# A change to a kernel

A Trainium2 kernel in raw Bass. Each change is traced through the code before it is run; then its result is given, and at the end why.

## The inputs

From the reference program:

~~~python
kernel_name = 'mk_prb_d1_jaxref_r8_8cc22e'
~~~

The reference program's inputs, by name, type and shape:

~~~text
L0_attn_x: float32 [32, 256, 128]
L0_attn_Wq: float32 [128, 128]
L0_attn_Wk: float32 [128, 128]
L0_attn_Wv: float32 [128, 256]
L0_attn_Wg: float32 [128, 256]
L0_attn_Wgk: float32 [128, 4]
L0_attn_bgk: float32 [4]
L0_attn_Wo: float32 [256, 128]
L0_attn_gnorm_w: float32 [64]
L0_ffn_gate_w: float32 [128, 8]
L0_ffn_w1: float32 [8, 128, 512]
L0_ffn_b1: float32 [8, 512]
L0_ffn_w2: float32 [8, 512, 128]
L0_ffn_b2: float32 [8, 128]
~~~

## The kernel

This version passes the check below. Parts that the changes do not touch are left out, as marked.

~~~python
from contextlib import ExitStack
import concourse.bass as bass
from concourse import mybir
ALU = mybir.AluOpType
ACT = mybir.ActivationFunctionType
AX = mybir.AxisListType
F32 = mybir.dt.float32
BF16 = mybir.dt.bfloat16
I32 = mybir.dt.int32
F32R = mybir.dt.float32r
P = 128
LN_EPS = 1e-5
RMS_EPS = 1e-5
GATE_NORM = 16.0
MASKED = -1e30
def turn(i, j, d, n):
    return i + (j + d) // n, (j + d) % n
class Chain:
    def __init__(self, eng, sem, per_step):
        self.eng, self.sem, self.per_step = eng, sem, per_step
    def begin(self, step):
        self.base, self.n = step * self.per_step, 0
    def up(self, ins):
        ins.then_inc(self.sem, 1)
        self.n += 1
    def wait(self):
        self.eng.wait_ge(self.sem, self.base + self.n)
    def end(self):
        assert self.n == self.per_step
def build_layer(nc, x, Wq, Wk, Wv, Wg, Wgk, bgk, Wo, gnorm_w, gate_w, w1, b1, w2, b2, out):
    SEQS, SEQ, D = x.shape
    TOKENS = SEQS * SEQ
    TILES = TOKENS // P
    H = Wgk.shape[1]
    DK = Wq.shape[1] // H
    DV = Wv.shape[1] // H
    HV = H * DV
    EXP, _, FF = w1.shape
    FC = FF // P
    NL = EXP + H
    assert D == P and H * DK == P and SEQ == 2 * P and HV == 2 * P and FF == 4 * P
    GT = 4
    GROUPS = TILES // GT
    R = 6
    BLOCKS = -(-(TILES + EXP - 1) // R) * R
    XW = D + 2
    BR = BLOCKS // (GROUPS // 2)
    WB = FF + FC + D
    TE = TILES * EXP
    TH = TILES * H
    KC = TE // P
    BAND = (2 * KC - 1) * P
# ... lines 53 to 56 left out
    sorted_dram = nc.dram_tensor("sorted_rows", [BLOCKS * P, XW], F32).ap()
    xt_dram = nc.dram_tensor("xn_transposed", [GROUPS, P, GT * P], F32).ap()
    gc_dram = nc.dram_tensor("decay_rows", [TH, P], F32).ap()
    with ExitStack() as ctx:
        def sb(name, shape, dt=F32):
            return ctx.enter_context(nc.sbuf_tensor(name, shape, dt))
        def ps(name, shape):
            return ctx.enter_context(nc.psum_tensor(name, shape, F32))
        def sem(name):
            return ctx.enter_context(nc.semaphore(name))
# ... lines 67 to 69 left out
        before = sb("before", [P, P], BF16)
# ... lines 71 to 134 left out
        be = sb("be", [P, BLOCKS], I32)
# ... lines 136 to 139 left out
        E = [sb(f"E{j}", [P, 2, H * P]) for j in range(2)]
# ... lines 141 to 156 left out
        on = sb("on", [P, 2, HV])
# ... lines 158 to 176 left out
        w_loaded = sem("w_loaded")
# ... lines 178 to 200 left out
        dve_late = sem("dve_late")
        wo_scaled = sem("wo_scaled")
        sort_cleared = sem("sort_cleared")
        xn_rows_ready = sem("xn_rows_ready")
        rows_ready = sem("rows_ready")
        placed = [sem(f"placed{j}") for j in range(2)]
# ... lines 207 to 223 left out
        dve_comb = sem("dve_comb")
        p_ready = sem("p_ready")
        kd_ready = sem("kd_ready")
        dve_on = sem("dve_on")
        s_copied = sem("s_copied")
        gate_ready = sem("gate_ready")
        res_ready = sem("res_ready")
# ... lines 231 to 241 left out
        STATS_N = 9
        W_LOADS = 1 + EXP * (1 + FC)
        COMB_N, ON_N, Y_N = 5, 2, 2
        LAST = SEQS - 1
        block = ctx.enter_context(nc.Block())
        @block.sync
        def _(sp):
            def load_x(i, q):
                if not (isinstance(i, int) and i == 0):
                    sp.wait_ge(x_loaded[q], i * 16)
                g = i * 4 + q
                sp.dma_start(x_all[:, bass.ds(g * GT, GT), :], x_t[:, bass.ds(g * GT, GT), :]).then_inc(x_loaded[q], 16)
            def store_xt(i, q):
                g = i * 4 + q
                sp.wait_ge(xts_ready, g + 1)
                sp.dma_start(xt_dram[bass.ds(g, 1), :, :].rearrange("a p n -> p (a n)"), xts[q % 2][:]).then_inc(xt_stored[q % 2], 16)
            def norm_step(i, q):
                if not (isinstance(i, int) and i + 1 >= GROUPS // 4):
                    load_x(i + 1, q)
                if not (isinstance(i, int) and i * 4 + q < 1):
                    store_xt(*turn(i, q, -1, 4))
# ... lines 263 to 270 left out
            def clear(a):
                sp.dma_start(cleared[:, a, :], blank[:].rearrange("p n c -> p (n c)")).then_inc(sort_cleared, 16)
            sp.wait_ge(blank_made, 2)
            for q in range(4):
                norm_step(GROUPS // 4 - 1, q)
                clear(q)
            store_xt(GROUPS // 4 - 1, 3)
            def load_xt(i, j):
                sp.dma_start(xT[j][:], xt_dram[bass.ds(i, 1), :, j * SEQ:(j + 1) * SEQ].rearrange("a p n -> p (a n)")).then_inc(xT_loaded[j], 16)
            for q in range(2):
                sp.wait_ge(xt_stored[q], GROUPS // 2 * 16)
            for j in range(2):
                load_xt(0, j)
            for a in range(4, BLOCKS // BR):
                clear(a)
            sp.wait_ge(act_route, 3)
            sp.dma_start(gc_dram.rearrange("(a p) t -> p a t", p=P), gcT[:]).then_inc(gc_stored, 16)
            sp.wait_ge(gc_stored, 16)
            def load_gc(i, j):
                s = i * 2 + j
                sp.dma_start(gcB[j][:].rearrange("p h t -> p (h t)"),
                             gc_dram[bass.ds(s * 2 * H, 2 * H), :].rearrange("r t -> (r t)").partition_broadcast(P)).then_inc(gcB_loaded[j], 16)
            def store_res(i, j):
                s = i * 2 + j
                sp.wait_ge(res_ready, s + 1)
                sp.dma_start(out_t[:, bass.ds(s * 2, 2), :], res[j][:]).then_inc(res_stored[j], 16)
            for j in range(2):
                load_gc(0, j)
            def step(i, j):
                s = i * 2 + j
                sp.wait_ge(k0_ready, s + 1)
                load_xt(i + 1, j)
                sp.wait_ge(e_ready, s + 1)
                load_gc(i + 1, j)
            for j in range(2):
                step(0, j)
            sp.dma_start(w1b[:, :, FF + FC:WB], b2.partition_broadcast(P)).then_inc(w_loaded, 16)
            with sp.Fori(1, 1 + EXP // 2) as i:
                for j in range(2):
                    step(i, j)
                    store_res(i - 1, j)
                    e = bass.ds((i - 1) * 2 + j, 1)
                    sp.dma_start(w1b[:, e, 0:FF], w1[e, :, :].rearrange("e d f -> d e f")).then_inc(w_loaded, 16)
                    for c in range(FC):
                        sp.dma_start(w2_sb[:, e, c, :], w2[e, c * P:(c + 1) * P, :].rearrange("e f d -> f e d")).then_inc(w_loaded, 16)
            with sp.Fori(1 + EXP // 2, SEQS // 2 - 1) as i:
                for j in range(2):
                    step(i, j)
                    store_res(i - 1, j)
            for j in range(2):
                store_res(SEQS // 2 - 2, j)
            for j in range(2):
                sp.wait_ge(placed[j], SEQS // 2 * 32)
            for j in range(2):
                store_res(SEQS // 2 - 1, j)
            def load_block(i, j):
                b = i * R + j
                if not (isinstance(i, int) and i == 0):
                    sp.wait_ge(dve_y, (b - R + 1) * Y_N)
                sp.dma_start(xg[j][:], sorted_dram[bass.ds(b * P, P), :]).then_inc(xg_loaded[j], 16)
            for j in range(R):
                load_block(0, j)
            with sp.Fori(1, BLOCKS // R) as i:
                for j in range(R):
                    load_block(i, j)
            for j in range(2):
                sp.wait_ge(res_stored[j], SEQS // 2 * 16)
        @block.gpsimd
        def _(pool):
            c = [0]
            def const(ins):
                ins.then_inc(pool_consts, 1)
                c[0] += 1
            nc.gpsimd.memset(neg_half[:], -0.5).then_inc(first_consts, 1)
            nc.gpsimd.memset(ident[:], 1.0).then_inc(first_consts, 1)
            pool.wait_ge(first_consts, 2)
            nc.gpsimd.affine_select(out=ident[:], in_=ident[:], pattern=[[1, P]], compare_op=ALU.is_equal,
                                    fill=0.0, base=0, channel_multiplier=-1).then_inc(first_consts, 1)
# ... lines 349 to 353 left out
            def rstd_step(i, q):
                g = i * 4 + q
                pool.wait_ge(dve_stats, (g + 1) * STATS_N)
                nc.gpsimd.tensor_tensor(rstd[:, bass.ds(g * GT, GT)], vpe[q][:], neg_half[:, 0:GT], ALU.pow).then_inc(rstd_ready, 1)
            rstd_step(0, 0)
            pool.wait_ge(pool_consts, c[0])
            const(nc.gpsimd.affine_select(out=upto[:], in_=upto[:], pattern=[[1, P]], compare_op=ALU.is_ge,
                                          fill=0.0, base=0, channel_multiplier=-1))
# ... lines 362 to 371 left out
            for h in range(H):
                pool.wait_ge(pool_consts, c[0])
                const(nc.gpsimd.memset(headmask[h * DK:(h + 1) * DK, h * DV:(h + 1) * DV], 1.0))
            pool.wait_ge(pool_consts, c[0])
            rstd_step(0, 3)
            const(nc.gpsimd.memset(qb[:], 0.0))
            nc.gpsimd.memset(blank[:], 0.0).then_inc(blank_made, 1)
            pool.wait_ge(blank_made, 1)
            nc.gpsimd.memset(blank[:, :, D + 1:D + 2], float(TOKENS)).then_inc(blank_made, 1)
            pool.wait_ge(first_band, 1)
            const(nc.gpsimd.affine_select(out=band[:], in_=band[:], pattern=[[1, BAND]], compare_op=ALU.is_ge,
                                          fill=0.0, base=-(KC - 1) * P - 1, channel_multiplier=-1))
            assert c[0] == POOL_CONSTS
            with pool.Fori(1, GROUPS // 4) as i:
                for q in range(4):
                    rstd_step(i, q)
            def dec(i, j):
                s = i * 2 + j
                pool.wait_ge(gcB_loaded[j], (i + 1) * 16)
                nc.gpsimd.tensor_tensor(gcB[j][:], gcB[j][:],
                                        gc[:, bass.ds(s * 2, 2), :].rearrange("p k h -> p (k h)").unsqueeze(2).to_broadcast([P, 2 * H, P]),
                                        ALU.subtract).then_inc(pool_dec, 1)
                pool.wait_ge(pool_dec, s * 2 + 1)
                pool.sem_inc(tick, 1)
                nc.gpsimd.affine_select(out=gcB[j][:], in_=gcB[j][:], pattern=[[0, 2 * H], [1, P]], compare_op=ALU.is_ge,
                                        fill=MASKED, base=0, channel_multiplier=-1).then_inc(pool_dec, 1)
            def rms_step(i, j):
                s = i * 2 + j
                pool.wait_ge(dve_comb, (s + 1) * COMB_N)
                nc.gpsimd.tensor_tensor(rms[:], msn[:], neg_half[:, 0:2 * H], ALU.pow).then_inc(rms_ready, 1)
            def place_rows(i, j):
                s = i * 2 + j
                pool.wait_ge(rows_ready, (s + 1) * 2)
                pool.sem_inc(tick, 1)
                for k in range(2):
                    nc.gpsimd.indirect_dma_start(out=sorted_dram, out_offset=bass.IndirectOffsetOnAxis(ap=pos_s[j][:, k:k + 1], axis=0),
                                                 in_=rows[j][:, k, :], in_offset=None).then_inc(placed[j], 16)
            def step(i, j):
                pool.wait_ge(dve_on, (i * 2 + j - 1) * ON_N)
                rms_step(*turn(i, j, -1, 2))
                dec(*turn(i, j, 1, 2))
                place_rows(i, j)
            pool.wait_ge(dve_route, ROUTE["gc"])
            dec(0, 0)
            dec(0, 1)
            rms_step(0, 0)
            dec(1, 0)
            pool.wait_ge(sort_cleared, BLOCKS // BR * 16)
            for j in range(2):
                place_rows(0, j)
            with pool.Fori(1, SEQS // 2 - 1) as i:
                for j in range(2):
                    step(i, j)
            last = SEQS // 2 - 1
            pool.wait_ge(dve_on, (LAST - 2) * ON_N)
            rms_step(last - 1, 1)
            dec(last, 1)
            place_rows(last, 0)
            pool.wait_ge(dve_on, (LAST - 1) * ON_N)
            rms_step(last, 0)
            place_rows(last, 1)
            pool.wait_ge(dve_on, LAST * ON_N)
            rms_step(last, 1)
            def scatter(i, j):
                b = i * R + j
                pool.wait_ge(dve_y, (b + 1) * Y_N)
                pool.wait_ge(sidx_ready, b + 1)
                pool.sem_inc(tick, 1)
                nc.gpsimd.indirect_dma_start(out=out_rows, out_offset=bass.IndirectOffsetOnAxis(ap=sidx[j][:], axis=0),
                                             in_=yw[j][:], in_offset=None, bounds_check=TOKENS - 1, oob_is_err=False,
                                             compute_op=ALU.add).then_inc(scattered[j], 16)
            for j in range(2):
                pool.wait_ge(res_stored[j], SEQS // 2 * 16)
            for j in range(R):
                scatter(0, j)
            with pool.Fori(1, BLOCKS // R) as i:
                for j in range(R):
                    scatter(i, j)
            for j in range(R):
                pool.wait_ge(scattered[j], BLOCKS // R * 16)
        @block.tensor
        def _(pe):
            def transposes(i, q):
                g = i * 4 + q
                pe.wait_ge(xn_ready, g + 1)
                if not (isinstance(i, int) and g < 2):
                    pe.wait_ge(xts_ready, g - 1)
                for k in range(GT):
                    last = nc.tensor.transpose(psA[:, q % 2, k * P:(k + 1) * P], xn[q][:, k, :], ident[:])
                last.then_inc(xt_ps_ready, 1)
            def logits(i, q):
                g = i * 4 + q
                pe.wait_ge(xts_ready, g + 1)
                for k in range(GT):
                    last = nc.tensor.matmul(ps_logits[:, bass.ds(g * GT + k, 1), 0:NL].rearrange("p a n -> p (a n)"), xts[q % 2][:, k * P:(k + 1) * P], wr_sb[:], start=True, stop=True)
                last.then_inc(lg_ready, 1)
            pe.wait_ge(first_consts, 3)
# ... lines 469 to 474 left out
            with pe.Fori(1, GROUPS // 4) as i:
                for q in range(4):
                    logits(*turn(i, q, -2, 4))
                    transposes(i, q)
            logits(GROUPS // 4 - 1, 2)
# ... lines 480 to 500 left out
            def proj(i, j):
# ... lines 502 to 512 left out
                if not first:
                    pe.wait_ge(v_copied, s)
                    pe.wait_ge(gate_ready, s)
                for k in range(2):
                    for n, (xp, wp) in enumerate(parts):
                        last = nc.tensor.matmul(psVG[:, k, :], xp[:, k * P:(k + 1) * P], wp[:, 2 * P:], start=(n == 0), stop=(n == 2))
                last.then_inc(vg_ready, 1)
            def scores(i, j):
                s = i * 2 + j
                pe.wait_ge(qk_copied, s + 1)
                if not (isinstance(i, int) and s == 0):
                    pe.wait_ge(p_ready, s * 2)
                for k in range(2):
                    nc.tensor.matmul(psA[:, k, :], kT[:, k * P:(k + 1) * P], qb[:, k, :, :].rearrange("p h t -> p (h t)"),
                                     start=True, stop=True).then_inc(a_ready, 1)
                if not (isinstance(i, int) and s == 0):
                    pe.wait_ge(dve_comb, (s - 1) * COMB_N + 1)
                nc.tensor.matmul(psKS[:, 0:P], xT[j][:, 0:P], wk_sb[:], start=True, stop=True).then_inc(k0_ready, 1)
            def outputs(i, j):
                s = i * 2 + j
                pe.wait_ge(kd_ready, s + 1)
                pe.wait_ge(v_copied, s + 1)
                nc.tensor.matmul(psKS[:, HV:2 * HV], kd[:], v_sb[j][:, 0, :], start=True, stop=True).then_inc(s_ready, 1)
                if not (isinstance(i, int) and s == 0):
                    pe.wait_ge(o_copied, s)
                for k in range(2):
                    pe.wait_ge(p_ready, s * 2 + k + 1)
                    for h in range(H):
                        last = nc.tensor.matmul(psO[:, k * HV + h * DV:k * HV + (h + 1) * DV], pr[:, k, h * P:(h + 1) * P],
                                                v_sb[j][:, k, h * DV:(h + 1) * DV], start=True, stop=True)
                last.then_inc(o_ready, 1)
                pe.wait_ge(s_copied, s + 1)
                nc.tensor.matmul(psKS[:, 0:HV], qT1[j][:], S_sb[:], start=True, stop=True).then_inc(inter_ready, 1)
            def transpose_on(i, j):
                s = i * 2 + j
                pe.wait_ge(dve_on, (s + 1) * ON_N)
                if not (isinstance(i, int) and s == 0):
                    pe.wait_ge(res_ready, s)
                for k in range(2):
                    for a in range(2):
                        last = nc.tensor.transpose(psT[:, (2 * k + a) * P:(2 * k + a + 1) * P], on[:, k, a * P:(a + 1) * P], ident[:])
                last.then_inc(oT_ps_ready, 1)
            def project_out(i, j):
                s = i * 2 + j
                pe.wait_ge(oT_copied, s + 1)
                for k in range(2):
                    for a in range(2):
                        last = nc.tensor.matmul(psT[:, k * D:(k + 1) * D], oT[:, 2 * k + a, :], wo_sb[:, a, :],
                                                start=(a == 0), stop=(a == 1))
                last.then_inc(wo_ready, 1)
            def step(i, j):
                scores(i, j)
                project_out(*turn(i, j, -2, 2))
                proj(*turn(i, j, 1, 2))
                outputs(i, j)
                transpose_on(*turn(i, j, -1, 2))
            pe.wait_ge(w_split, 6)
            pe.wait_ge(dve_route, ROUTE["gdiff"])
            proj(0, 0)
            pe.wait_ge(dve_route, ROUTE["read"])
            scores(0, 0)
            proj(0, 1)
            outputs(0, 0)
            scores(0, 1)
            proj(1, 0)
            outputs(0, 1)
            transpose_on(0, 0)
            pe.wait_ge(wo_scaled, 2)
            with pe.Fori(1, SEQS // 2 - 1) as i:
                for j in range(2):
                    step(i, j)
            last = SEQS // 2 - 1
            step(last, 0)
            scores(last, 1)
            project_out(last - 1, 1)
            outputs(last, 1)
            transpose_on(last, 0)
            project_out(last, 0)
            transpose_on(last, 1)
            project_out(last, 1)
            psXT = [psQK, psKS]
            psY = [psO, psT]
            pe.wait_ge(dve_late, 8)
            def transpose_rows(i, j):
                b = i * R + j
                pe.wait_ge(xg_loaded[j], (i + 1) * 16)
                if not (isinstance(i, int) and b < 2):
                    pe.wait_ge(xgT_copied, b - 1)
                nc.tensor.transpose(psXT[j % 2][:, 0:P], xg[j][:, 0:D], ident[:]).then_inc(xgT_ps_ready, 1)
            def layer1(i, j):
                b = i * R + j
                pe.wait_ge(xgT_copied, b + 1)
                pe.wait_ge(w_copied, b + 1)
                if not (isinstance(i, int) and b < 2):
                    pe.wait_ge(gelu_done, b - 1)
                for c in range(FC):
                    last = nc.tensor.matmul(psVG[:, j % 2, c * P:(c + 1) * P], wbuf[j % 3][:, c * P:(c + 1) * P], xgT[j % 2][:],
                                            start=True, stop=True)
                last.then_inc(h_ready, 1)
            def layer2(i, j, e):
                b = i * R + j
                pe.wait_ge(gelu_done, b + 1)
                if not (isinstance(i, int) and b < 2):
                    pe.wait_ge(dve_y, (b - 2) * Y_N + 1)
                for c in range(FC):
                    last = nc.tensor.matmul(psY[j % 2][:, 0:D], hid[j % 2][:, c, :],
                                            w2_sb[:, bass.ds(e, 1), c, :].rearrange("p a d -> p (a d)"),
                                            start=(c == 0), stop=(c == FC - 1))
                last.then_inc(y_ready, 1)
            pe.wait_ge(res_ready, SEQS)
            pe.wait_ge(dve_comb, SEQS * COMB_N)
            pe.wait_ge(gate_ready, SEQS)
            pe.wait_ge(w_loaded, W_LOADS * 16)
            transpose_rows(0, 0)
            def step(i, j):
                layer1(i, j)
                if not (isinstance(i, int) and i * R + j == 0):
                    e = pe.value_load(be[0:1, bass.ds(i * R + j - 1, 1)], min_val=0, max_val=EXP - 1)
                if not (isinstance(i, int) and i * R + j + 1 >= BLOCKS):
                    transpose_rows(*turn(i, j, 1, R))
                if not (isinstance(i, int) and i * R + j == 0):
                    layer2(*turn(i, j, -1, R), e)
            for j in range(R):
                step(0, j)
            with pe.Fori(1, BLOCKS // R - 1) as i:
                for j in range(R):
                    step(i, j)
            for j in range(R):
                step(BLOCKS // R - 1, j)
            layer2(BLOCKS // R - 1, R - 1, pe.value_load(be[0:1, BLOCKS - 1:BLOCKS], min_val=0, max_val=EXP - 1))
        @block.scalar
        def _(act):
            act.dma_start(wr_sb[:, 0:EXP], gate_w).then_inc(small_loaded, 16)
            act.dma_start(wr_sb[:, EXP:NL], Wgk).then_inc(small_loaded, 16)
            act.dma_start(bgk_bc[:], bgk.partition_broadcast(P)).then_inc(small_loaded, 16)
            for a in range(2):
                act.dma_start(gn_col[a * DV:(a + 1) * DV, :], gnorm_w.rearrange("(d a) -> d a", a=1)).then_inc(small_loaded, 16)
            act.dma_start(b1_rows[:], b1.rearrange("e (c f) -> (e c) f", f=P)).then_inc(small_loaded, 16)
            act.dma_start(wo_raw[:], Wo.rearrange("(a p) d -> p a d", p=P)).then_inc(proj_loaded, 16)
            act.dma_start(wq_sb[:], Wq).then_inc(proj_loaded, 16)
            act.dma_start(wk_sb[:], Wk).then_inc(proj_loaded, 16)
            act.dma_start(wvg_sb[:, 0:HV], Wv).then_inc(proj_loaded, 16)
            act.dma_start(wvg_sb[:, HV:2 * HV], Wg).then_inc(proj_loaded, 16)
            act.wait_ge(first_consts, 2)
            nc.scalar.activation(warm[:], neg_half[:], ACT.Exp)
            def copy_xt(i, q):
                g = i * 4 + q
                act.wait_ge(xt_ps_ready, g + 1)
                if not (isinstance(i, int) and g < 2):
                    s2, t2 = (q % 2, i * 2 + q // 2)
                    act.wait_ge(xt_stored[s2], t2 * 16)
                    act.wait_ge(lg_ready, g - 1)
                nc.scalar.copy(xts[q % 2][:], psA[:, q % 2, :]).then_inc(xts_ready, 1)
            def norm_tile(to, t):
                return nc.scalar.activation(to, x_all[:, bass.ds(t, 1), :].rearrange("p a d -> p (a d)"), ACT.Identity,
                                            bias=nmr[:, bass.ds(t, 1)], scale=rstd[:, bass.ds(t, 1)])
            def apply_norm(i, q):
                g = i * 4 + q
                act.wait_ge(nmr_ready, g + 1)
                if not (isinstance(i, int) and i == 0):
                    act.wait_ge(xt_ps_ready, g - 3)
                for k in range(GT):
                    last = norm_tile(xn[q][:, k, :], g * GT + k)
                last.then_inc(xn_ready, 1)
            def norm_step(i, q):
                apply_norm(i, q)
                if not (isinstance(i, int) and i * 4 + q < 1):
                    copy_xt(*turn(i, q, -1, 4))
            for q in range(4):
                norm_step(0, q)
# ... lines 683 to 702 left out
            def copy_qk(i, j):
                s = i * 2 + j
                act.wait_ge(qk_ready, s + 1)
                if not (isinstance(i, int) and s == 0):
                    act.wait_ge(a_ready, s * 2)
                for h in range(H):
                    r = slice(h * DK, (h + 1) * DK)
                    nc.scalar.activation(qb[r, :, h, :], psQK[r, 0:SEQ].rearrange("p (k t) -> p k t", k=2), ACT.Copy, scale=float(DK) ** -0.5)
                if not (isinstance(i, int) and s < 2):
                    act.wait_ge(inter_ready, s - 1)
                nc.scalar.activation(qT1[j][:], psQK[:, P:SEQ], ACT.Copy, scale=float(DK) ** -0.5)
                nc.scalar.copy(kT[:], psQK[:, SEQ:2 * SEQ]).then_inc(qk_copied, 1)
            def tanh(i, j):
                s = i * 2 + j
                act.wait_ge(vg_ready, s + 1)
                if not (isinstance(i, int) and s == 0):
                    act.wait_ge(gate_ready, s)
                nc.scalar.activation(th[:], psVG[:, :, HV:2 * HV], ACT.Tanh, scale=0.5)
            def copy_v(i, j):
                s = i * 2 + j
                if not (isinstance(i, int) and s < 2):
                    act.wait_ge(o_ready, s - 1)
                nc.scalar.copy(v_sb[j][:], psVG[:, :, 0:HV]).then_inc(v_copied, 1)
            def exp_dec(i, j):
                s = i * 2 + j
                act.wait_ge(pool_dec, (s + 1) * 2)
                if not (isinstance(i, int) and s < 2):
                    act.wait_ge(p_ready, (s - 1) * 2)
                nc.scalar.activation(E[j][:].rearrange("p k n -> p (k n)"), gcB[j][:].rearrange("p h t -> p (h t)"), ACT.Exp).then_inc(e_ready, 1)
            def copy_o(i, j):
                s = i * 2 + j
                act.wait_ge(o_ready, s + 1)
                if not (isinstance(i, int) and s == 0):
                    act.wait_ge(dve_on, (s - 1) * ON_N + 1)
                nc.scalar.copy(oo[:].rearrange("p k n -> p (k n)"), psO[:]).then_inc(o_copied, 1)
            def copy_oT(i, j):
                s = i * 2 + j
                act.wait_ge(oT_ps_ready, s + 1)
                if not (isinstance(i, int) and s == 0):
                    act.wait_ge(wo_ready, s)
                nc.scalar.copy(oT[:].rearrange("p a t -> p (a t)"), psT[:]).then_inc(oT_copied, 1)
            def split_hi(i, j):
                act.wait_ge(xT_loaded[j], (i + 1) * 16)
                nc.scalar.copy(x_hi[j][:], xT[j][:]).then_inc(hi_ready, 1)
            def norm_rows(i, j):
                s = i * 2 + j
                if not (isinstance(i, int) and s < 2):
                    act.wait_ge(placed[j], i * 32)
                for k in range(2):
                    last = norm_tile(rows[j][:, k, 0:D], s * 2 + k)
                last.then_inc(xn_rows_ready, 1)
            norm_rows(0, 0)
            copy_qk(0, 0)
            tanh(0, 0)
            copy_v(0, 0)
            exp_dec(0, 0)
            copy_qk(0, 1)
            tanh(0, 1)
            copy_v(0, 1)
            def step(i, j):
                exp_dec(*turn(i, j, 1, 2))
                copy_qk(*turn(i, j, 2, 2))
                tanh(*turn(i, j, 2, 2))
                copy_v(*turn(i, j, 2, 2))
                norm_rows(*turn(i, j, 2, 2))
                if not (isinstance(i, int) and i * 2 + j + 3 > LAST):
                    split_hi(*turn(i, j, 3, 2))
                copy_o(*turn(i, j, 1, 2))
                copy_oT(i, j)
            split_hi(1, 0)
            norm_rows(0, 1)
            copy_o(0, 0)
            step(0, 0)
            step(0, 1)
            with act.Fori(1, SEQS // 2 - 2) as i:
                for j in range(2):
                    step(i, j)
            last = SEQS // 2 - 1
            step(last - 1, 0)
            step(last - 1, 1)
            exp_dec(last, 1)
            copy_o(last, 1)
            copy_oT(last, 0)
            copy_oT(last, 1)
            psXT = [psQK, psKS]
            def copy_rows(i, j):
                b = i * R + j
                act.wait_ge(xgT_ps_ready, b + 1)
                if not (isinstance(i, int) and b < 2):
                    act.wait_ge(h_ready, b - 1)
                nc.scalar.copy(xgT[j % 2][:], psXT[j % 2][:, 0:P]).then_inc(xgT_copied, 1)
            def gelu(i, j):
                b = i * R + j
                act.wait_ge(h_ready, b + 1)
                if not (isinstance(i, int) and b < 2):
                    act.wait_ge(y_ready, b - 1)
                for c in range(FC):
                    last = nc.scalar.activation(hid[j % 2][:, c, :], psVG[:, j % 2, c * P:(c + 1) * P], ACT.Gelu,
                                                bias=wbuf[j % 3][:, FF + c:FF + c + 1])
                last.then_inc(gelu_done, 1)
            def step(i, j):
                if not (isinstance(i, int) and i * R + j + 1 >= BLOCKS):
                    copy_rows(*turn(i, j, 1, R))
                gelu(i, j)
            copy_rows(0, 0)
            for j in range(R):
                step(0, j)
            with act.Fori(1, BLOCKS // R - 1) as i:
                for j in range(R):
                    step(i, j)
            for j in range(R):
                step(BLOCKS // R - 1, j)
        @block.vector
        def _(dve):
            c_stats = Chain(dve, dve_stats, STATS_N)
            def statistics(i, q):
                g = i * 4 + q
                c_stats.begin(g)
                dve.wait_ge(x_loaded[q], (i + 1) * 16)
                for k in range(GT):
                    c_stats.up(nc.vector.bn_stats(stats[q][:, k, :], x_all[:, bass.ds(g * GT + k, 1), :].rearrange("p a d -> p (a d)")))
                c_stats.wait()
                dve.sem_inc(tick, 1)
                for k in range(GT):
                    c_stats.up(nc.vector.bn_aggr(mv[q][:, k, :], stats[q][:, k, :]))
                c_stats.wait()
                c_stats.up(nc.vector.tensor_scalar(vpe[q][:], mv[q][:, :, 1], LN_EPS, None, ALU.add))
                c_stats.end()
            def mean_term(i, q):
                g = i * 4 + q
                dve.wait_ge(rstd_ready, g + 1)
                at = bass.ds(g * GT, GT)
                nc.vector.scalar_tensor_tensor(nmr[:, at], mv[q][:, :, 0], -1.0, rstd[:, at], ALU.mult, ALU.mult).then_inc(nmr_ready, 1)
            def norm_step(i, q):
                if not (isinstance(i, int) and i * 4 + q + 1 >= GROUPS):
                    statistics(*turn(i, q, 1, 4))
                mean_term(i, q)
            statistics(0, 0)
# ... lines 841 to 860 left out
            def split_lo(i, j):
                s = i * 2 + j
                dve.wait_ge(hi_ready, s + 1)
                nc.vector.tensor_tensor(x_lo[j][:], xT[j][:], x_hi[j][:].bitcast(F32), ALU.subtract).then_inc(lo_ready, 1)
            c = Chain(dve, dve_route, 0)
            c.begin(0)
            def then(ins, name=None):
                c.up(ins)
                if name:
                    assert ROUTE[name] == c.n, (name, c.n)
                c.wait()
            def bc(ap, shape):
                return ap.to_broadcast(shape)
# ... lines 874 to 914 left out
            def late(ins):
                c_late.up(ins)
                c_late.wait()
            def sort_data():
                late(nc.vector.tensor_copy(pos_i[:], pos[:]))
                late(nc.vector.tensor_copy(extra[:, :, 1], ids[:]))
                dve.wait_ge(act_route, 7)
                late(nc.vector.tensor_reduce(sumex[:], ex[:], AX.X, ALU.add))
                late(nc.vector.reciprocal(extra[:, :, 0], sumex[:]))
            def scale_wo():
                dve.wait_ge(proj_loaded, 16 * 5)
                for a in range(2):
                    nc.vector.tensor_scalar(wo_sb[:, a, :], wo_raw[:, a, :], gn_col[:, 0:1], 0.5, ALU.mult, ALU.mult).then_inc(wo_scaled, 1)
            def block_experts():
                late(nc.vector.tensor_copy(iota_f[:], iota_i[:]))
                late(nc.vector.tensor_tensor(isge[:], bc(iota_f[:, 0:BLOCKS].unsqueeze(2), [P, BLOCKS, EXP - 1]),
                                             bc(upto_e[:, 0:EXP - 1].unsqueeze(1), [P, BLOCKS, EXP - 1]), ALU.is_ge))
                late(nc.vector.tensor_reduce(be_f[:], isge[:], AX.X, ALU.add))
                late(nc.vector.tensor_copy(be[:], be_f[:]))
            def add_extra(i, j):
                s = i * 2 + j
                if not (isinstance(i, int) and s < 2):
                    dve.wait_ge(placed[j], i * 32)
                nc.vector.tensor_copy(pos_s[j][:], pos_i[:, bass.ds(s * 2, 2)]).then_inc(rows_ready, 1)
                nc.vector.tensor_copy(rows[j][:, :, D:XW], extra[:, bass.ds(s * 2, 2), :]).then_inc(rows_ready, 1)
            c_comb = Chain(dve, dve_comb, COMB_N)
            c_on = Chain(dve, dve_on, ON_N)
            def combine(i, j):
                s = i * 2 + j
                c_comb.begin(s)
                dve.wait_ge(inter_ready, s + 1)
                c_comb.up(nc.vector.tensor_tensor(inter[:].rearrange("p (h d) -> p h d", d=DV), psKS[:, 0:HV].rearrange("p (h d) -> p h d", d=DV),
                                                  bc(e_q[:, bass.ds(s * 2 + 1, 1), :].rearrange("p a h -> p (a h)").unsqueeze(2), [P, H, DV]), ALU.mult))
                c_comb.wait()
                dve.wait_ge(o_copied, s + 1)
                c_comb.up(nc.vector.tensor_tensor(oo[:, 1, :], inter[:], oo[:, 1, :], ALU.add))
                c_comb.wait()
                c_comb.up(nc.vector.tensor_tensor(sq[:], oo[:], oo[:], ALU.mult))
                c_comb.wait()
                c_comb.up(nc.vector.tensor_reduce(ms[:], sq[:].rearrange("p k (h d) -> p (k h) d", d=DV), AX.X, ALU.add))
                c_comb.wait()
                c_comb.up(nc.vector.tensor_scalar(msn[:], ms[:], 1.0 / DV, RMS_EPS, ALU.mult, ALU.add))
                c_comb.end()
            def probs(i, j):
                s = i * 2 + j
                dve.wait_ge(e_ready, s + 1)
                if not (isinstance(i, int) and s == 0):
                    dve.wait_ge(o_ready, s)
                for k in range(2):
                    dve.wait_ge(a_ready, s * 2 + k + 1)
                    nc.vector.tensor_tensor(pr[:, k, :], psA[:, k, :], E[j][:, k, :], ALU.mult).then_inc(p_ready, 1)
            def decay_k(i, j):
                s = i * 2 + j
                dve.wait_ge(k0_ready, s + 1)
                nc.vector.tensor_tensor(kd[:].rearrange("p (h d) -> p h d", d=DK), psKS[:, 0:P].rearrange("p (h d) -> p h d", d=DK),
                                        bc(e_k[:, bass.ds(s * 2, 1), :].rearrange("p a h -> p (a h)").unsqueeze(2), [P, H, DK]), ALU.mult).then_inc(kd_ready, 1)
            def normed(i, j):
                s = i * 2 + j
                c_on.begin(s)
                c_on.up(nc.vector.tensor_tensor(og[:], oo[:], gate[j][:], ALU.mult))
                c_on.wait()
                dve.wait_ge(rms_ready, s + 1)
                if not (isinstance(i, int) and s == 0):
                    dve.wait_ge(oT_ps_ready, s)
                c_on.up(nc.vector.tensor_tensor(on[:].rearrange("p k (h d) -> p (k h) d", d=DV), og[:].rearrange("p k (h d) -> p (k h) d", d=DV),
                                                bc(rms[:].unsqueeze(2), [P, 2 * H, DV]), ALU.mult))
                c_on.end()
            def copy_state(i, j):
                s = i * 2 + j
                dve.wait_ge(s_ready, s + 1)
                if not (isinstance(i, int) and s == 0):
                    dve.wait_ge(inter_ready, s)
                nc.vector.tensor_tensor(S_sb[:], psKS[:, HV:2 * HV], headmask[:], ALU.mult).then_inc(s_copied, 1)
            def make_gate(i, j):
                s = i * 2 + j
                dve.wait_ge(v_copied, s + 1)
                nc.vector.scalar_tensor_tensor(gate[j][:], th[:], 1.0, psVG[:, :, HV:2 * HV], ALU.add, ALU.mult).then_inc(gate_ready, 1)
            def residual(i, j):
                s = i * 2 + j
                dve.wait_ge(wo_ready, s + 1)
                if not (isinstance(i, int) and s < 2):
                    dve.wait_ge(res_stored[j], i * 16)
                nc.vector.tensor_tensor(res[j][:], psT[:, 0:2 * D].rearrange("p (k d) -> p k d", d=D), x_all[:, bass.ds(s * 2, 2), :],
                                        ALU.add).then_inc(res_ready, 1)
            make_gate(0, 0)
            probs(0, 0)
            decay_k(0, 0)
            sort_data()
            copy_state(0, 0)
            make_gate(0, 1)
            split_lo(1, 0)
            add_extra(0, 0)
            add_extra(0, 1)
            scale_wo()
            combine(0, 0)
            probs(0, 1)
            decay_k(0, 1)
            normed(0, 0)
            copy_state(0, 1)
            split_lo(1, 1)
            make_gate(1, 0)
            block_experts()
            c_late.end()
            def step(i, j):
                combine(*turn(i, j, -1, 2))
                probs(i, j)
                decay_k(i, j)
                normed(*turn(i, j, -1, 2))
                copy_state(i, j)
                residual(i - 1, j)
                make_gate(*turn(i, j, 1, 2))
                split_lo(*turn(i, j, 2, 2))
                add_extra(i, j)
            with dve.Fori(1, SEQS // 2 - 1) as i:
                for j in range(2):
                    step(i, j)
            last = SEQS // 2 - 1
            combine(last - 1, 1)
            probs(last, 0)
            decay_k(last, 0)
            normed(last - 1, 1)
            copy_state(last, 0)
            make_gate(last, 1)
            residual(last - 1, 0)
            add_extra(last, 0)
            combine(last, 0)
            probs(last, 1)
            decay_k(last, 1)
            normed(last, 0)
            copy_state(last, 1)
            residual(last - 1, 1)
            add_extra(last, 1)
            combine(last, 1)
            normed(last, 1)
            residual(last, 0)
            residual(last, 1)
            c_y = Chain(dve, dve_y, Y_N)
            psY = [psO, psT]
            def copy_w(i, j):
                b = i * R + j
                e = dve.value_load(be[0:1, bass.ds(b, 1)], min_val=0, max_val=EXP - 1)
                if not (isinstance(i, int) and b < 3):
                    dve.wait_ge(gelu_done, b - 2)
                nc.vector.tensor_copy(wbuf[j % 3], w1b[:, bass.ds(e, 1), :].rearrange("p a n -> p (a n)")).then_inc(w_copied, 1)
            def weigh(i, j):
                b = i * R + j
                c_y.begin(b)
                if not (isinstance(i, int) and i == 0):
                    dve.wait_ge(scattered[j], i * 16)
                dve.wait_ge(xg_loaded[j], (i + 1) * 16)
                nc.vector.tensor_copy(sidx[j][:], xg[j][:, D + 1:XW]).then_inc(sidx_ready, 1)
                dve.wait_ge(y_ready, b + 1)
                c_y.up(nc.vector.tensor_tensor(yb[j % 2][:], psY[j % 2][:, 0:D], wbuf[j % 3][:, FF + FC:WB], ALU.add))
                c_y.wait()
                c_y.up(nc.vector.tensor_scalar(yw[j][:], yb[j % 2][:], xg[j][:, D:D + 1], None, ALU.mult))
                c_y.end()
            dve.wait_ge(w_loaded, W_LOADS * 16)
            copy_w(0, 0)
            copy_w(0, 1)
            def step(i, j):
                if not (isinstance(i, int) and i * R + j + 2 >= BLOCKS):
                    copy_w(*turn(i, j, 2, R))
                weigh(i, j)
            for j in range(R):
                step(0, j)
            with dve.Fori(1, BLOCKS // R - 1) as i:
                for j in range(R):
                    step(i, j)
            for j in range(R):
                step(BLOCKS // R - 1, j)
POOL_CONSTS = 19
SMALL = 6
ROUTE = {"az": 2, "d": 4, "g": 6, "onehot": 10, "gc": 11, "gdiff": 12, "count": 14, "read": 22, "all": 24}
_INS = ["L0_attn_x", "L0_attn_Wq", "L0_attn_Wk", "L0_attn_Wv", "L0_attn_Wg", "L0_attn_Wgk", "L0_attn_bgk", "L0_attn_Wo",
        "L0_attn_gnorm_w", "L0_ffn_gate_w", "L0_ffn_w1", "L0_ffn_b1", "L0_ffn_w2", "L0_ffn_b2"]
def kernel(**inputs):
    import numpy as _np
    import concourse.bacc as _bacc
    from concourse import mybir as _mybir
    from concourse.bass_utils import run_bass_kernel_spmd as _run
    nc = _bacc.Bacc("TRN2", target_bir_lowering=False, num_devices=1)
    arrays, args = {}, []
    for name in _INS:
        a = _np.ascontiguousarray(inputs[name])
        arrays[f"in_{name}_dram"] = a
        args.append(nc.dram_tensor(f"in_{name}_dram", a.shape, _mybir.dt.from_np(a.dtype), kind="ExternalInput").ap())
    shape = inputs["L0_attn_x"].shape
    args.append(nc.dram_tensor("out_0_dram", shape, _mybir.dt.float32, kind="ExternalOutput").ap())
    build_layer(nc, *args)
    r = _run(nc, [arrays], core_ids=[0])
    return r.results[0]["out_0_dram"]
~~~

## The check

Each version is built for the chip and then run in the instruction-level simulator with its race detector on. The run must end, and the outputs must be finite and agree with the reference within bounds. A version can fail by a data race, a semaphore race, a deadlock, NaN or inf, wrong values, a read of memory that it has not written, or a refusal by the build. The simulator fills memory that was never written with NaN and refuses most reads of bytes that still belong to an earlier tile.

## Change 1, to the kernel above

~~~diff
--- before.py
+++ after.py
@@ -319,17 +319,17 @@
                     store_res(i - 1, j)
             for j in range(2):
                 store_res(SEQS // 2 - 2, j)
-            for j in range(2):
-                sp.wait_ge(placed[j], SEQS // 2 * 32)
-            for j in range(2):
-                store_res(SEQS // 2 - 1, j)
             def load_block(i, j):
                 b = i * R + j
                 if not (isinstance(i, int) and i == 0):
                     sp.wait_ge(dve_y, (b - R + 1) * Y_N)
                 sp.dma_start(xg[j][:], sorted_dram[bass.ds(b * P, P), :]).then_inc(xg_loaded[j], 16)
+            for j in range(2):
+                sp.wait_ge(placed[j], SEQS // 2 * 32)
             for j in range(R):
                 load_block(0, j)
+            for j in range(2):
+                store_res(SEQS // 2 - 1, j)
             with sp.Fori(1, BLOCKS // R) as i:
                 for j in range(R):
                     load_block(i, j)
@@ -401,6 +401,7 @@
                 nc.gpsimd.tensor_tensor(rms[:], msn[:], neg_half[:, 0:2 * H], ALU.pow).then_inc(rms_ready, 1)
             def place_rows(i, j):
                 s = i * 2 + j
+                pool.wait_ge(xn_rows_ready, s + 1)
                 pool.wait_ge(rows_ready, (s + 1) * 2)
                 pool.sem_inc(tick, 1)
                 for k in range(2):
@@ -427,9 +428,9 @@
             rms_step(last - 1, 1)
             dec(last, 1)
             place_rows(last, 0)
+            place_rows(last, 1)
             pool.wait_ge(dve_on, (LAST - 1) * ON_N)
             rms_step(last, 0)
-            place_rows(last, 1)
             pool.wait_ge(dve_on, LAST * ON_N)
             rms_step(last, 1)
             def scatter(i, j):
@@ -581,18 +582,8 @@
             with pe.Fori(1, SEQS // 2 - 1) as i:
                 for j in range(2):
                     step(i, j)
-            last = SEQS // 2 - 1
-            step(last, 0)
-            scores(last, 1)
-            project_out(last - 1, 1)
-            outputs(last, 1)
-            transpose_on(last, 0)
-            project_out(last, 0)
-            transpose_on(last, 1)
-            project_out(last, 1)
             psXT = [psQK, psKS]
             psY = [psO, psT]
-            pe.wait_ge(dve_late, 8)
             def transpose_rows(i, j):
                 b = i * R + j
                 pe.wait_ge(xg_loaded[j], (i + 1) * 16)
@@ -619,12 +610,7 @@
                                             w2_sb[:, bass.ds(e, 1), c, :].rearrange("p a d -> p (a d)"),
                                             start=(c == 0), stop=(c == FC - 1))
                 last.then_inc(y_ready, 1)
-            pe.wait_ge(res_ready, SEQS)
-            pe.wait_ge(dve_comb, SEQS * COMB_N)
-            pe.wait_ge(gate_ready, SEQS)
-            pe.wait_ge(w_loaded, W_LOADS * 16)
-            transpose_rows(0, 0)
-            def step(i, j):
+            def block_step(i, j):
                 layer1(i, j)
                 if not (isinstance(i, int) and i * R + j == 0):
                     e = pe.value_load(be[0:1, bass.ds(i * R + j - 1, 1)], min_val=0, max_val=EXP - 1)
@@ -632,13 +618,30 @@
                     transpose_rows(*turn(i, j, 1, R))
                 if not (isinstance(i, int) and i * R + j == 0):
                     layer2(*turn(i, j, -1, R), e)
-            for j in range(R):
-                step(0, j)
+            last = SEQS // 2 - 1
+            step(last, 0)
+            scores(last, 1)
+            project_out(last - 1, 1)
+            outputs(last, 1)
+            transpose_on(last, 0)
+            project_out(last, 0)
+            pe.wait_ge(dve_late, 8)
+            pe.wait_ge(w_loaded, W_LOADS * 16)
+            pe.wait_ge(gate_ready, SEQS)
+            transpose_rows(0, 0)
+            pe.wait_ge(dve_comb, LAST * COMB_N + 1)
+            block_step(0, 0)
+            transpose_on(last, 1)
+            block_step(0, 1)
+            project_out(last, 1)
+            pe.wait_ge(res_ready, SEQS)
+            for j in range(2, R):
+                block_step(0, j)
             with pe.Fori(1, BLOCKS // R - 1) as i:
                 for j in range(R):
-                    step(i, j)
+                    block_step(i, j)
             for j in range(R):
-                step(BLOCKS // R - 1, j)
+                block_step(BLOCKS // R - 1, j)
             layer2(BLOCKS // R - 1, R - 1, pe.value_load(be[0:1, BLOCKS - 1:BLOCKS], min_val=0, max_val=EXP - 1))
         @block.scalar
         def _(act):
@@ -777,13 +780,6 @@
             with act.Fori(1, SEQS // 2 - 2) as i:
                 for j in range(2):
                     step(i, j)
-            last = SEQS // 2 - 1
-            step(last - 1, 0)
-            step(last - 1, 1)
-            exp_dec(last, 1)
-            copy_o(last, 1)
-            copy_oT(last, 0)
-            copy_oT(last, 1)
             psXT = [psQK, psKS]
             def copy_rows(i, j):
                 b = i * R + j
@@ -796,22 +792,32 @@
                 act.wait_ge(h_ready, b + 1)
                 if not (isinstance(i, int) and b < 2):
                     act.wait_ge(y_ready, b - 1)
+                if isinstance(i, int) and b < 2:
+                    act.wait_ge(*[(dve_comb, SEQS * COMB_N), (dve_on, SEQS * ON_N)][b])
                 for c in range(FC):
                     last = nc.scalar.activation(hid[j % 2][:, c, :], psVG[:, j % 2, c * P:(c + 1) * P], ACT.Gelu,
                                                 bias=wbuf[j % 3][:, FF + c:FF + c + 1])
                 last.then_inc(gelu_done, 1)
-            def step(i, j):
+            def block_step(i, j):
                 if not (isinstance(i, int) and i * R + j + 1 >= BLOCKS):
                     copy_rows(*turn(i, j, 1, R))
                 gelu(i, j)
+            last = SEQS // 2 - 1
+            step(last - 1, 0)
+            step(last - 1, 1)
+            exp_dec(last, 1)
+            copy_o(last, 1)
+            copy_oT(last, 0)
             copy_rows(0, 0)
-            for j in range(R):
-                step(0, j)
+            block_step(0, 0)
+            copy_oT(last, 1)
+            for j in range(1, R):
+                block_step(0, j)
             with act.Fori(1, BLOCKS // R - 1) as i:
                 for j in range(R):
-                    step(i, j)
+                    block_step(i, j)
             for j in range(R):
-                step(BLOCKS // R - 1, j)
+                block_step(BLOCKS // R - 1, j)
         @block.vector
         def _(dve):
             c_stats = Chain(dve, dve_stats, STATS_N)
@@ -1028,31 +1034,12 @@
             with dve.Fori(1, SEQS // 2 - 1) as i:
                 for j in range(2):
                     step(i, j)
-            last = SEQS // 2 - 1
-            combine(last - 1, 1)
-            probs(last, 0)
-            decay_k(last, 0)
-            normed(last - 1, 1)
-            copy_state(last, 0)
-            make_gate(last, 1)
-            residual(last - 1, 0)
-            add_extra(last, 0)
-            combine(last, 0)
-            probs(last, 1)
-            decay_k(last, 1)
-            normed(last, 0)
-            copy_state(last, 1)
-            residual(last - 1, 1)
-            add_extra(last, 1)
-            combine(last, 1)
-            normed(last, 1)
-            residual(last, 0)
-            residual(last, 1)
             c_y = Chain(dve, dve_y, Y_N)
             psY = [psO, psT]
-            def copy_w(i, j):
+            def expert_of(i, j):
+                return dve.value_load(be[0:1, bass.ds(i * R + j, 1)], min_val=0, max_val=EXP - 1)
+            def copy_w(i, j, e):
                 b = i * R + j
-                e = dve.value_load(be[0:1, bass.ds(b, 1)], min_val=0, max_val=EXP - 1)
                 if not (isinstance(i, int) and b < 3):
                     dve.wait_ge(gelu_done, b - 2)
                 nc.vector.tensor_copy(wbuf[j % 3], w1b[:, bass.ds(e, 1), :].rearrange("p a n -> p (a n)")).then_inc(w_copied, 1)
@@ -1068,20 +1055,47 @@
                 c_y.wait()
                 c_y.up(nc.vector.tensor_scalar(yw[j][:], yb[j % 2][:], xg[j][:, D:D + 1], None, ALU.mult))
                 c_y.end()
+            last = SEQS // 2 - 1
+            combine(last - 1, 1)
+            probs(last, 0)
+            decay_k(last, 0)
+            normed(last - 1, 1)
+            copy_state(last, 0)
+            make_gate(last, 1)
+            residual(last - 1, 0)
+            add_extra(last, 0)
+            add_extra(last, 1)
+            combine(last, 0)
+            probs(last, 1)
+            decay_k(last, 1)
+            normed(last, 0)
+            copy_state(last, 1)
+            residual(last - 1, 1)
             dve.wait_ge(w_loaded, W_LOADS * 16)
-            copy_w(0, 0)
-            copy_w(0, 1)
-            def step(i, j):
+            dve.wait_ge(p_ready, SEQS * 2)
+            copy_w(0, 0, expert_of(0, 0))
+            combine(last, 1)
+            copy_w(0, 1, expert_of(0, 1))
+            normed(last, 1)
+            residual(last, 0)
+            residual(last, 1)
+            def block_step(i, j, e):
                 if not (isinstance(i, int) and i * R + j + 2 >= BLOCKS):
-                    copy_w(*turn(i, j, 2, R))
+                    copy_w(*turn(i, j, 2, R), e)
+                if j + 1 < R and not (isinstance(i, int) and i * R + j + 3 >= BLOCKS):
+                    e = expert_of(*turn(i, j, 3, R))
                 weigh(i, j)
+                return e
+            e = expert_of(0, 2)
             for j in range(R):
-                step(0, j)
+                e = block_step(0, j, e)
             with dve.Fori(1, BLOCKS // R - 1) as i:
+                e = expert_of(*turn(i, 0, 2, R))
                 for j in range(R):
-                    step(i, j)
+                    e = block_step(i, j, e)
+            e = expert_of(BLOCKS // R - 1, 2)
             for j in range(R):
-                step(BLOCKS // R - 1, j)
+                e = block_step(BLOCKS // R - 1, j, e)
 POOL_CONSTS = 19
 SMALL = 6
 ROUTE = {"az": 2, "d": 4, "g": 6, "onehot": 10, "gc": 11, "gdiff": 12, "count": 14, "read": 22, "all": 24}
~~~

### Trace

1. Hunks in order.
- SP: the `load_block(0, j)` loads (xg[0..5], xg_loaded) move ahead of `store_res(SEQS // 2 - 1, j)`, still after the `placed` waits.
- Pool: `place_rows` gains `wait_ge(xn_rows_ready, s + 1)`. `place_rows(last, 1)` moves ahead of the `dve_on` wait of (LAST-1)*ON_N.
- PE: the last attention work interleaves with block steps 0 and 1 (psQK, psKS, psVG, psO, psT), and `res_ready >= SEQS` is waited later.
- ACT: `copy_rows(0,0)` and block step 0 come before `copy_oT(last,1)`. `gelu` gains waits for b 0 and 1.
- DVE: `add_extra(last,1)`, `copy_w(0,0)` and `copy_w(0,1)` move earlier. The expert index is read one block ahead (`be`, wbuf).

2. Pool and the rows. Can `place_rows(last,1)` hang? It needs xn_rows_ready SEQS and rows_ready 2*SEQS. `norm_rows(last,1)` is in ACT `step(last-1, 1)` and waits placed[1] >= last*32. `place_rows(last-1,1)` in the Pool loop's last trip meets that. Before it, ACT has `exp_dec(last,0)`, fed by `dec(last,0)` from the same Pool trip, and `copy_qk(last,1)`, fed by PE `step(last,0)`. Neither needs `rms_step(last,0)`. On DVE, `add_extra(last,1)` waits the same placed count. The path closes without a cycle. The rows data is now ordered directly by xn_rows_ready, and pos_s and the extra columns by rows_ready.

3. Does `rms_step(last,0)` still avoid overwriting rms under `normed(last-1,1)`? The wait of (LAST-1)*ON_N still stands directly before it.

4. SP. The block loads read sorted_dram after both `placed` waits of SEQS//2*32. The clears precede placement through Pool's `sort_cleared` wait. The final stores come next and depend on nothing in the later Fori. DVE `residual(last,0)` waits res_stored[0] >= last*16, supplied by stores 0 to last-1, all issued before the `placed` waits. Where xg is allocated is left out, so any sharing of its bytes cannot be judged.

5. PSUM on PE, in order.
- `transpose_rows(0,0)` writes psQK. Its last reader is `copy_qk(last,1)`, and `scores(last,1)` waited qk_copied SEQS.
- `layer1(0,0)` writes psVG half 0. `tanh`, `copy_v` and `make_gate` of LAST are behind gate_ready >= SEQS, since make_gate waits v_copied and ACT's tanh precedes copy_v.
- `transpose_rows(0,1)` writes psKS. `combine(last,1)` reads psKS only in its first instruction, counted by LAST*COMB_N+1. `copy_state` is covered by s_copied in outputs.
- `transpose_on(last,1)` writes psT. It waits res_ready >= LAST, which is `residual(last,0)`, and oT_copied LAST was waited by project_out(last,0).
- `layer1(0,1)` writes psVG half 1, at 512 fp32 a different bank from the half gelu(0,0) reads.
- `transpose_rows(0,2)` writes psQK after xgT_copied >= 1.

6. Is psO free for `layer2(0,0)`, which writes it inside block_step(0,1) with no o_copied wait? It waits gelu_done >= 1. gelu(0,0) now waits dve_comb SEQS*COMB_N, and combine(last,1) waited o_copied SEQS. The chain is by completion, so `copy_o(last,1)` has finished.

7. psT for `layer2(0,1)`: block_step(0,2) follows `pe.wait_ge(res_ready, SEQS)`. The projection's result has been read by `residual(last,1)`. project_out(last,1) itself waits oT_copied SEQS before overwriting psT. No layer2 into psT lies between.

8. Deadlock across the interleave.
- DVE `copy_w(0,0)` waits w_loaded, issued long before by SP, and p_ready 2*SEQS, its own finished probs. w_copied becomes 1.
- DVE combine(last,1) waits inter_ready SEQS and o_copied SEQS. PE outputs(last,1) and ACT copy_o(last,1) precede all block work.
- `copy_w(0,1)` brings w_copied to 2. normed(last,1) waits rms_ready SEQS (Pool, after dve_on LAST*ON_N, already reached) and oT_ps_ready LAST.
- residual(last,0) waits wo_ready LAST, from PE project_out(last,0), fed by ACT copy_oT(last,0), which precedes copy_rows.
- PE block_step(0,0) needs xgT_copied 1 and w_copied 1. ACT copy_rows(0,1) then needs xgT_ps_ready 2, issued in that PE step. gelu(0,0) needs h_ready 1 and the combine count.
- PE transpose_on(last,1) needs dve_on SEQS*ON_N and res_ready LAST. ACT copy_oT(last,1) needs only that transpose and wo_ready LAST.
- PE block_step(0,1) needs xgT_copied 2, w_copied 2 and gelu_done 1, all before ACT's copy_oT. project_out(last,1) follows, then residual(last,1).
- ACT copy_rows(0,2) needs xgT_ps_ready 3 and h_ready 1; gelu(0,1) needs h_ready 2 and dve_on. Nothing waits backward.

9. Expert indices. Phase one: expert_of(0,2) is block 2. Step j=0 copies block 2 and fetches 3; j=4 copies 6 and fetches 7; j=5 copies 7 with that value and fetches none. The Fori trip i=1 starts with turn(1,0,2), block 8, and j=0 copies block 8. In the last trip (base B = BLOCKS-6), j=2 fetches B+5, j=3 copies B+5, and later steps do neither. Every index matches. `be` is complete on DVE, because each `late` waits its own increment; PE has dve_late >= 8 (4 from sort_data, 4 from block_experts).

10. wbuf reuse. b = 0, 1, 2 fill the three buffers for the first time. b=3 waits gelu_done 1, and weigh(0,0) has read wbuf[0]'s b2 part before block_step(0,1) copies block 3? Block 3 is copied at j=1, after weigh(0,0) at j=0, whose `c_y.wait()` completes the add. That holds. gelu's bias bytes follow w_copied through layer1's h_ready.

11. Shared bytes. wbuf and hid definitions are left out. Does early copy_w(0,0) or copy_w(0,1) hit live attention data? The wait on p_ready covers readers of E, and the gelu waits cover readers inside combine and normed: sq is read by the fourth combine instruction, og by the second normed one. If a hidden alias were of `pr`, PE outputs would not be covered by p_ready. No printed line shows that.

12. Names. PE and ACT attention `step` is no longer overshadowed, since the block version is `block_step`. `last` inside the nested functions is local. The list index `[b]` in gelu is reached only for b 0 or 1.

13. Weighing: each printed PSUM, semaphore and index path closes. The riskiest new access is layer2(0,0) into psO, closed by the dve_comb wait in gelu followed by gelu_done >= 1. The remaining risk is an unseen alias of wbuf, hid, xg or xgT. The forecast is that the version will pass.

Verdict before the run: it passes the check (chance of passing: 80 in 100).

### Result

The version passed the check.

## Why change 1 passed

A near version failed with a data race:

~~~text
RaceCondition: Single-core race (core 0)
READ(rows1) without proper synchronization with prior op WRITE(rows1) which is Activation instruction #540, but this READ is only synchronized with Activation instructions through #539. The current op is SDMA packets on SWDGE queue 0 (qPoolDynamic) engines 0,1,2,3,4,5,6,7,8,9,10,11,12,13,14,15 (#62 on engine 0).
Prior Instruction I-3214 : ACT Activation wait:S[placed1]>=480 out=[dt.float32@rows1_set:[[260, 128], [1, 128]]] in=[dt.float32@x_all_set+7936:[[8192, 128], [1, 128]], dt.float32@nmr_set+62:[[64, 128], [1, 1]], dt.float32@rstd_set+62:[[64, 128], [1, 1]], 0] func=ActivationFunctionType.Identity 
[cut]
~~~

From that version to this one:

~~~diff
--- before.py
+++ after.py
@@ -402,4 +402,5 @@
             def place_rows(i, j):
                 s = i * 2 + j
+                pool.wait_ge(xn_rows_ready, s + 1)
                 pool.wait_ge(rows_ready, (s + 1) * 2)
                 pool.sem_inc(tick, 1)
~~~

The easiest place to break is the DMA read of `rows[j]` in `place_rows(last, 1)`. ACT writes columns 0:D in `norm_rows`; DVE writes the rest in `add_extra`, which raises `rows_ready`.

In the starting kernel, `rows_ready` also covered ACT's write indirectly. `add_extra(last, 1)` came after `combine(last, 0)`, whose `dve.wait_ge(o_copied, s + 1)` waits for `copy_o(last, 0)`, and ACT issues that after `norm_rows(last, 1)`.

The change moves `add_extra(last, 1)` ahead of `combine(last, 0)`. DVE has then seen ACT only up to `copy_v(last, 1)`, through `make_gate(last, 1)`. The Pool wait on `dve_on` for `(LAST - 1) * ON_N` would not help either: through `probs(last, 0)`, which DVE issues before `normed(last - 1, 1)`, it reaches `exp_dec(last, 0)`, which ACT still issues before that `norm_rows`.

`pool.wait_ge(xn_rows_ready, s + 1)` restores the order. The near version differs only by that line. Its message names the unordered ACT write: `placed1>=480` gives i = 15, and `x_all_set+7936` is tile 62, so s = 31, the last `norm_rows`. The reader is a Pool DMA of `rows1`. Order reaches only #539, likely `copy_v(last, 1)`.

The deciding rule, that a read of what another engine wrote needs a wait or a barrier covering its producer's completion, comes from the message and the code's semaphores.

On a chip. No chip run of this version is shown, and a pass in the simulator leaves that open.

The trace in hindsight. The forecast was right. Step 2 decided the critical access: "The rows data is now ordered directly by xn_rows_ready". It did not show that moving `add_extra(last,1)` ahead of `combine(last,0)`, together with `place_rows(last,1)` ahead of `rms_step(last,0)`, removed the older indirect order, so the weight of that wait was missed. Step 13 ranked psO as riskiest instead; its chain through `dve_comb` and `gelu_done` does hold.



Steps 4, 11 and 13 left open whether unseen definitions of xg, wbuf, hid, xgT or pr share bytes. The pass settles that no such sharing trips the checker; the layout stays unprinted. The semaphore values of step 8 and the block indices of step 9 recount correctly.

To carry over. When a producer's signalling instruction is moved earlier on its queue, list every other engine's writes that its semaphore covered only through waits now behind it, and check that the consumer still waits for each of those writes, directly or through another chain.
